# A change to a kernel

A Trainium2 kernel in raw Bass. Each change is traced through the code before it is run; then its result is given, and at the end why.

## The inputs

The reference program's inputs, by name, type and shape:

~~~text
x: float32 [8, 512, 512]
ctx_2048: float32 [8, 512, 1024]
mask_BxS2_fk1: float32 [8, 512]
L0_attn_pos: float32 [1023, 1, 512]
L0_attn_in_proj_weight: float32 [1536, 512]
L0_attn_in_proj_bias: float32 [1536]
L0_attn_pos_proj_weight: float32 [512, 512]
L0_attn_pos_proj_bias: float32 [512]
L0_attn_out_proj_weight: float32 [512, 512]
L0_attn_out_proj_bias: float32 [512]
L0_attn_r_w_bias: float32 [16, 32]
L0_attn_r_r_bias: float32 [16, 32]
L0_xattn_W_src: float32 [1024, 1024]
L0_xattn_b_src: float32 [1024]
L0_xattn_W_tgt: float32 [512, 512]
L0_xattn_b_tgt: float32 [512]
L0_xattn_W_out: float32 [512, 1024]
L0_xattn_b_out: float32 [512]
L0_ffn_w1: float32 [2048, 512]
L0_ffn_b1: float32 [2048]
L0_ffn_w2: float32 [512, 2048]
L0_ffn_b2: float32 [512]
~~~

## The kernel

This version passes the check below. Parts that the changes do not touch are left out, as marked.

~~~python
from contextlib import ExitStack
import concourse.bass as bass
from concourse import mybir
F32 = mybir.dt.float32
F16 = mybir.dt.float16
F8 = mybir.dt.float8e4
ALU = mybir.AluOpType
ACT = mybir.ActivationFunctionType
AX = mybir.AxisListType
P = 128
E = 512
KT = E // P
T = 8
B = 512
# ... lines 15 to 19 left out
NBATCH = 8
H2, D2 = 8, 64
DV = D2 + 1
# ... lines 23 to 27 left out
BQ, BO, BS, BG = 0, 3 * E, 4 * E, 4 * E + 2 * E
# ... lines 29 to 31 left out
class Sems:
    def __init__(self, nc, ctx):
        self.nc, self.ctx = nc, ctx
    def __call__(self, name):
        return self.ctx.enter_context(self.nc.semaphore(name))
def wait_from(eng, sem, value):
    if not isinstance(value, int) or value > 0:
        eng.wait_ge(sem, value)
def all_stored(sp, w):
    for i in range(2):
        sp.wait_ge(w.st_out[i], 16 * 2 * 8 * NBATCH // 2)
    for i in range(3):
        sp.wait_ge(w.x1_out[i], 16 * len(range(i, NB * T, 3)))
def stand_alone(eng, sem):
    eng.sem_inc(sem, 1)
def layer_norm_factors(pool, w, mv, vs, out, done, at):
    pool.tensor_tensor(vs[:, :], mv[:, 1:2], w.consts[:, 1:2], ALU.add).then_inc(done, 1)
    pool.wait_ge(done, at + 1)
    pool.tensor_tensor(out[:, 0:1], vs[:, :], w.consts[:, 0:1], ALU.pow).then_inc(done, 1)
    pool.wait_ge(done, at + 2)
    pool.tensor_tensor(out[:, 2:3], mv[:, 0:1], out[:, 0:1], ALU.mult).then_inc(done, 1)
    pool.wait_ge(done, at + 3)
    pool.tensor_tensor(out[:, 1:2], w.consts[:, 2:3], out[:, 2:3], ALU.subtract).then_inc(done, 1)
# ... lines 55 to 59 left out
def scale_rows(act, raw, step):
    act.activation(raw, raw, ACT.Copy, scale=WS).then_inc(step, 1)
def negated_high_rows(dve, rows, raw, step):
    dve.tensor_scalar(rows, raw, -1.0, None, ALU.mult).then_inc(step, 1)
def split_rows(dve, rows, raw, ident, step):
    dve.scalar_tensor_tensor(out=rows, in0=rows, scalar=ident[0:2, 1:2], in1=raw, op0=ALU.mult,
                             op1=ALU.add).then_inc(step, 1)
def prepare_a(nc, ctx, d, w):
    sb = lambda name, shape, dt: ctx.enter_context(nc.sbuf_tensor(name, shape, dt))
    sem = Sems(nc, ctx)
    win_n = sb("win_n", [P, 12, E], F32)
    wo_n, wp_n = w.q[:, 0:4, :], w.q[:, 4:8, :]
    wpT = w.k[:, 0:4, :]
    pos_n = sb("pos_n", [R, E], F32)
# ... lines 74 to 78 left out
    rww = sb("rww", [2, E], F32)
# ... lines 80 to 83 left out
    made, zeroed, scaled = sem("a_made"), sem("a_zeroed"), sem("a_scaled")
    loaded = {n: sem(f"a_ld_{n}") for n in ("win0", "win1", "win2", "wo", "wp", "small")}
    tr_filled, tr_hi, tr_lo = sem("a_tr_filled"), sem("a_tr_hi"), sem("a_tr_lo")
    pos_filled, pos_ready, pb_ready = sem("a_pos_filled"), sem("a_pos_ready"), sem("a_pb_ready")
    g_filled, g_hi, g_lo, step = sem("a_g_filled"), sem("a_g_hi"), sem("a_g_lo"), sem("a_step")
# ... lines 89 to 94 left out
    with nc.Block() as block:
        @block.sync
        def _(sp):
            sp.dma_start(wp_n[:, :, :], d.pos_w.rearrange("(o p) k -> p o k", p=P)).then_inc(loaded["wp"], 16)
            for i in range(3):
                sp.dma_start(win_n[:, 4 * i:4 * i + 4, :], d.in_w[i * E:(i + 1) * E, :].rearrange(
# ... lines 101 to 108 left out
        def _(act):
# ... lines 110 to 114 left out
            with nc.allow_non_contiguous_dma(reason="a bias as a column"):
                act.dma_start(bcols[:, 0, :], d.pos_b.rearrange("(o p) -> p o", p=P)).then_inc(loaded["small"], 16)
                act.dma_start(bcols[:, 1, :], d.in_b[0:E].rearrange("(o p) -> p o", p=P)).then_inc(loaded["small"], 16)
# ... lines 118 to 120 left out
            for n, (name, _, hi, lo) in enumerate(jobs):
                if n == POS_AT:
                    act.wait_ge(pos_filled, 1)
                    act.activation(posT[:, :, :], posb[:, 0:KT * R].rearrange("p (k r) -> p k r", k=KT),
                                   ACT.Copy).then_inc(pos_ready, 1)
# ... lines 126 to 128 left out
                if n == G_AT:
                    for i in range(2):
                        act.wait_ge(g_filled, i + 1)
                        act.activation(w.gT[0][:, 2 * i:2 * i + 2, :, :],
                                       gb[i][:, :].rearrange("p (k h r) -> p k h r", k=2, h=H1), ACT.Copy,
# ... lines 134 to 136 left out
                act.activation(hi, src, ACT.Copy, scale=1.0 if lo is None else WS).then_inc(tr_hi, 1)
        @block.gpsimd
        def _(pool):
# ... lines 140 to 145 left out
            pool.memset(w.rows[:, :], 0.0).then_inc(zeroed, 1)
# ... lines 147 to 188 left out
        def _(dve):
            def biases_and_projected_positions():
# ... lines 191 to 194 left out
                dve.tensor_tensor(raw[:, 0:E], raw[:, 0:E], rww[:, :], ALU.add).then_inc(step, 1)
                dve.wait_ge(pos_filled, 2)
                for q in range(4):
                    rows = slice(32 * q, 32 * q + 32)
                    dve.tensor_tensor(pb[rows, :, q, :], posb[rows, 256:256 + 4 * R].rearrange("p (o r) -> p o r", o=4),
                                      bcols[rows, 0, :].unsqueeze(2).to_broadcast([32, 4, R]),
# ... lines 201 to 203 left out
            def position_weights():
                dve.wait_ge(g_filled, 3)
                dve.tensor_scalar(raw[:, BG:NROW], g0b[0:2, 0:256], WS, None, ALU.mult).then_inc(step, 1)
                for n in range(2):
                    dve.wait_ge(g_hi, n + 1)
                    dve.scalar_tensor_tensor(
                        out=w.gT[1][:, 2 * n:2 * n + 2, :, :].rearrange("p k h r -> p (k h r)"), in0=gb[n][:, :],
                        scalar=WS, in1=w.gT[0][:, 2 * n:2 * n + 2, :, :].rearrange("p k h r -> p (k h r)"),
                        op0=ALU.mult, op1=ALU.subtract).then_inc(g_lo, 1)
                dve.wait_ge(step, 6)
                negated_high_rows(dve, w.rows[0:2, BG:NROW], raw[:, BG:NROW], step)
                dve.wait_ge(step, 7)
                split_rows(dve, w.rows[0:2, BG:NROW], raw[:, BG:NROW], w.ident, step)
            for n, (name, _, hi, lo) in enumerate(jobs):
                if n == POS_AT:
                    biases_and_projected_positions()
                if n == POS_AT + 3:
                    dve.wait_ge(scaled, 1)
                    dve.wait_ge(zeroed, 3)
                    negated_high_rows(dve, w.rows[0:2, 0:BG], raw[:, 0:BG], step)
                if n == POS_AT + 5:
                    dve.wait_ge(step, 4)
                    split_rows(dve, w.rows[0:2, 0:BG], raw[:, 0:BG], w.ident, step)
# ... lines 227 to 232 left out
                else:
                    dve.scalar_tensor_tensor(out=lo, in0=src, scalar=WS, in1=hi, op0=ALU.mult,
                                             op1=ALU.subtract).then_inc(tr_lo, 1)
RING = 3
QUARTERS = 8 * NBATCH
# ... lines 238 to 288 left out
def phase_a(nc, ctx, d, w):
    sb = lambda name, shape, dt: ctx.enter_context(nc.sbuf_tensor(name, shape, dt))
    sem = Sems(nc, ctx)
    pair = lambda name, shape: [sb(f"{name}_{x}", shape, F16) for x in ("hi", "lo")]
# ... lines 293 to 302 left out
    ctx1 = sb("ctx1", [P, E], F32)
    mx = ctx1[:, 0:T * H1]
    c1T = pair("c1T", [P, KT, P])
    x1 = [sb(f"x1_{i}", [P, E], F32) for i in range(3)]
    small = sb("small", [P, 42], F32)
    stats = [small[:, 6 * i:6 * i + 6] for i in range(3)]
    mv = [small[:, 18 + 2 * i:20 + 2 * i] for i in range(3)]
    rstd = [small[:, 24 + 3 * i:27 + 3 * i] for i in range(3)]
    mk = [small[:, 33 + 2 * i:35 + 2 * i] for i in range(2)]
    mks = [small[:, 37 + 2 * i:39 + 2 * i] for i in range(2)]
    vs = small[:, 41:42]
    bank = lambda name: ctx.enter_context(nc.psum_tensor(name, [P, 512], F32))
# ... lines 315 to 317 left out
    names = ("row_hi", "row_lo", "pj_filled", "pj_copied", "sm_filled", "sm_hi", "sm_lo", "om_filled", "om_used",
             "sc_prod", "sc_done", "av_prod", "av_half", "av_done", "probs", "exped", "ln_stats", "ln_mv", "ln_rstd",
             "ln_done", "mk_scaled")
    s = {n: sem("A_" + n) for n in names}
    turned = [sem(f"A_turned{i}") for i in range(RING)]
    res_ld = [sem(f"A_res_ld{i}") for i in range(3)]
    cn_ld, mk_ld = ([sem(f"A_{n}{i}") for i in range(2)] for n in ("cn_ld", "mk_ld"))
    ws_filled, ws_hi, ws_lo = (sem("A_ws_" + n) for n in ("filled", "hi", "lo"))
# ... lines 326 to 333 left out
    bank4 = lambda z: z[:, :].rearrange("p (j c) -> p j c", j=4)
    def ws_job(n):
        o, kk = n // 2, n % 2
        hi, lo = (z[:, 4 * kk:4 * kk + 4, o * P:(o + 1) * P] for z in w.wsT)
        return w.ws_n[o][:, kk * 512:(kk + 1) * 512], sm_b[n % 3], hi, lo
# ... lines 339 to 349 left out
    with nc.Block() as block:
        @block.sync
        def _(sp):
# ... lines 353 to 361 left out
            def turn(kind, i):
# ... lines 363 to 366 left out
                if kind == "o" and i:
                    sp.wait_ge(s["om_filled"], i)
# ... lines 369 to 378 left out
            def store_stage(n):
                sp.wait_ge(s["sm_lo"], n + 1)
                batch, hs, c = n // 8, (n % 8) // 4, n % 4
                for z in range(2):
                    if c < 2:
                        dst = kt_out[batch, z, :, 2 * c:2 * c + 2, hs * 256:(hs + 1) * 256]
                        src = stage[n % 2][z][:, :].rearrange("p (o s) -> p o s", o=2)
                    else:
                        dst = v_out[batch, z, 2 * hs + c - 2]
                        src = stage[n % 2][z][:, :]
                    sp.dma_start(dst, src).then_inc(st_out[n % 2], 16)
            def load_residual(n):
                if n >= 3:
                    sp.wait_ge(x1_out[n % 3], 16 * (n // 3))
                sp.dma_start(x1[n % 3][:, :], x_in[n // T, n % T]).then_inc(res_ld[n % 3], 16)
# ... lines 394 to 406 left out
            for g in range(plan.STEPS):
# ... lines 408 to 422 left out
                for n in plan.tiles(g - 1):
                    load_residual(n)
# ... lines 425 to 435 left out
        def _(pool):
# ... lines 437 to 442 left out
            def row_lo(kind, i):
                u = plan.use_no[kind, i]
                hi, lo = rows16[u % RING]
                pool.wait_ge(s["row_hi"], u + 1)
                pool.tensor_tensor(lo[:, :], row_source(kind, i), hi[:, :], ALU.subtract).then_inc(s["row_lo"], 1)
            def norm_factors(n):
                pool.wait_ge(s["ln_mv"], n + 1)
                layer_norm_factors(pool, w, mv[n % 3], vs, rstd[n % 3], s["ln_rstd"], 4 * n)
# ... lines 451 to 453 left out
            for g in range(plan.STEPS):
                for n in plan.tiles(g - 3):
                    norm_factors(n)
# ... lines 457 to 462 left out
        def _(pe):
# ... lines 464 to 471 left out
            def projection(kind, i):
                t, n = i % T, plan.pj_no[kind, i]
                if kind == "p":
                    rel = slice(T - 1 - t, 2 * T - 1 - t)
                    rhs = [z[:, :, :, rel] for z in w.gT]
                    bias = w.rows[:, BG:NROW].rearrange("p (h r) -> p h r", h=H1)[:, :, rel]
                    out = pj_b[n % 3][:, 0:P].rearrange("p (h r) -> p h r", h=H1)
                else:
                    a = "qkv".index(kind)
                    rhs = [z[:, :, a * E:(a + 1) * E] for z in w.winT]
                    bias, out = w.rows[:, a * E:(a + 1) * E], pj_b[n % 3][:, :]
# ... lines 483 to 489 left out
            def output_projection(n):
                wait_turned(pe, "o", n)
                if n >= 2:
                    pe.wait_ge(s["om_used"], n - 1)
# ... lines 494 to 497 left out
                pe.matmul(out, w.ones[:, 0:P], w.rows[:, BO:BS], start=False, stop=True).then_inc(s["om_filled"], 1)
            def context_products(n):
# ... lines 500 to 505 left out
                if c < 2:
                    for o in range(2):
                        rows = slice((2 * c + o) * P, (2 * c + o + 1) * P)
                        dst = out[:, o * 256:(o + 1) * 256]
                        for j in range(CT):
                            for m, (a, z) in enumerate(terms([z[:, j, rows] for z in w.wsT],
                                                             [z[:, j, :] for z in cT[buf]])):
                                pe.matmul(dst, a, z, start=(j == 0 and m == 0), stop=False)
                        mm = pe.matmul(dst, w.rows[:, BS + (2 * c + o) * P:BS + (2 * c + o + 1) * P],
                                       w.ones[:, 0:256], start=False, stop=True)
                else:
                    cols = slice((c - 2) * P, (c - 1) * P)
                    for j in range(CT):
                        for m, (a, z) in enumerate(terms([z[:, j, cols] for z in cT[buf]],
                                                         [z[:, j, E:2 * E] for z in w.wsT])):
                            pe.matmul(out[:, :], a, z, start=(j == 0 and m == 0), stop=False)
                    mm = pe.matmul(out[:, :], w.ones[:, 0:P], w.rows[:, BS + E:BS + 2 * E], start=False, stop=True)
# ... lines 523 to 537 left out
        def _(act):
            def row_hi(kind, i):
# ... lines 540 to 548 left out
                act.activation(rows16[u % RING][0][:, :], row_source(kind, i), ACT.Copy).then_inc(s["row_hi"], 1)
            def copy_projection(kind, i):
# ... lines 551 to 559 left out
                dst = {"q": q, "k": k, "v": v, "p": bd}[kind]
                src = pj_b[n % 3]
                src = src[:, 0:P].rearrange("p (h r) -> p h r", h=H1) if kind == "p" else src[:, :]
                act.activation(dst[:, t], src, ACT.Copy, scale=1.0 / WS).then_inc(s["pj_copied"], 1)
            def stage_hi(n):
# ... lines 565 to 571 left out
                act.activation(stage[n % 2][0][:, :], sm_b[n % 3][:, :], ACT.Copy, scale=scale).then_inc(s["sm_hi"], 1)
            def normalize(n):
                act.wait_ge(s["ln_rstd"], 4 * n + 4)
                f = rstd[n % 3]
# ... lines 576 to 580 left out
            def weights_hi(n):
                _, bank, hi, _ = ws_job(n)
                act.wait_ge(ws_filled, n + 1)
                act.activation(hi, bank4(bank), ACT.Copy, scale=WS).then_inc(ws_hi, 1)
            firsts = list(plan.first_uses)
            for use in firsts[:3]:
                row_hi(*use)
            for t in range(T):
                weights_hi(2 * t)
                weights_hi(2 * t + 1)
                for use in firsts[3 + t:4 + t]:
                    row_hi(*use)
                copy_projection("k", t)
            copy_projection("q", 0)
            for use in firsts[3 + T:]:
                row_hi(*use)
            for g in range(plan.STEPS):
                for use in plan.uses(g):
                    row_hi(*use)
# ... lines 600 to 608 left out
        def _(dve):
            def stage_lo(n):
                scale = mks[(n // 4) % 2][:, n % 4 - 2:n % 4 - 1] if n % 4 >= 2 else 1.0 / WS
                hi, lo = stage[n % 2]
                dve.wait_ge(s["sm_hi"], n + 1)
                dve.scalar_tensor_tensor(out=lo[:, :], in0=sm_b[n % 3][:, :], scalar=scale, in1=hi[:, :],
                                         op0=ALU.mult, op1=ALU.subtract).then_inc(s["sm_lo"], 1)
            def score_products(b, t):
# ... lines 617 to 623 left out
                dve.tensor_tensor(prod[:, :, :], q[:, t, :].unsqueeze(1).to_broadcast([P, T, E]), k[:, :, :],
# ... lines 625 to 630 left out
            def softmax(b):
# ... lines 632 to 643 left out
                dve.tensor_tensor(flat, flat, wide, ALU.subtract).then_inc(s["probs"], 1)
# ... lines 645 to 671 left out
            def residual_and_moments(n):
                i = n % 3
                dve.wait_ge(s["om_filled"], n + 1)
                dve.wait_ge(res_ld[i], 16 * (n // 3 + 1))
                dve.scalar_tensor_tensor(out=x1[i][:, :], in0=om_b[n % 2][:, :], scalar=1.0 / WS, in1=x1[i][:, :],
                                         op0=ALU.mult, op1=ALU.add).then_inc(s["om_used"], 1)
                dve.wait_ge(s["om_used"], n + 1)
                dve.bn_stats(stats[i][:, :], x1[i][:, :]).then_inc(s["ln_stats"], 1)
                dve.wait_ge(s["ln_stats"], n + 1)
                dve.bn_aggr(mv[i][:, :], stats[i][:, :]).then_inc(s["ln_mv"], 1)
            for n in range(16):
                _, bank, hi, lo = ws_job(n)
                dve.wait_ge(ws_hi, n + 1)
                dve.scalar_tensor_tensor(out=lo, in0=bank4(bank), scalar=WS, in1=hi, op0=ALU.mult,
                                         op1=ALU.subtract).then_inc(ws_lo, 1)
# ... lines 687 to 710 left out
def phase_b(nc, ctx, d, w):
    sb = lambda name, shape, dt: ctx.enter_context(nc.sbuf_tensor(name, shape, dt))
    sem = Sems(nc, ctx)
    pair = lambda name, shape: [sb(f"{name}_{x}", shape, F16) for x in ("hi", "lo")]
    wtT, wxT, w1T = pair("wtT", [P, KT, E]), pair("wxT", [P, 2 * KT, E]), pair("w1T", [P, KT, FF])
    w2T = sb("w2T", [P, FT, E], F8)
    rows_b = sb("rows_b", [P, E], F16)
    b2q = sb("b2q", [P, E], F16)
    b1, bt = sb("b1", [P, FT], F32), sb("bt", [P, 4], F32)
    ident16 = sb("ident16", [P, P], F16)
# ... lines 721 to 725 left out
    q1 = sb("q1", [P, H2, B], F16)
    q2 = sb("q2", [P, H2, B], F16)
    k2 = sb("k2", [P, H2, B], F16)
    k1 = sb("k1", [P, H2, B], F16)
    v_hi, v_lo = sb("v_hi", [P, 4, H2, DV], F16), sb("v_lo", [P, 4, E], F16)
    mz = sb("mz", [P, 8, DV], F16)
    mrow = sb("mrow", [P, B], F32)
    mneg = sb("mneg", [P, B], F32)
    mcol = sb("mcol", [P, 4], F32)
    mbias = sb("mbias", [P, 4], F32)
    junk = sb("junk", [P, B], F16)
    mx = sb("mxb", [P, 2, 4], F32)
    ph = pair("p", [P, 4, B])
    rden = sb("rden", [P, 2, 4], F32)
    oT = pair("oT", [P, KT, B])
    x2T = pair("x2T", [P, KT, B])
    hq = sb("hq", [P, FT, B], F8)
    w1_n = [z[:, 2 * i:2 * i + 2, :].rearrange("p a b -> p (a b)").bitcast(F32) for z in x2T for i in range(2)]
# ... lines 744 to 749 stand in the diff
    vs = sb("vsb", [P, 1], F32)
    bank = lambda name: ctx.enter_context(nc.psum_tensor(name, [P, 512], F32))
    st_b = [bank(f"b_st{i}") for i in range(2)]
    sx_b = [bank(f"b_sx{i}") for i in range(2)]
    ff_b = [bank(f"b_ff{i}") for i in range(2)]
    av_b, mr_b = bank("b_av"), bank("b_mr")
# ... lines 756 to 762 stand in the diff
             "w2_filled", "w2_done")
    s = {n: sem("B_" + n) for n in names}
# ... lines 765 to 770 stand in the diff
    x1_in = w.x1_d.rearrange("b (tt p) e -> b p tt e", p=P)
    k_in = w.kT_d.rearrange("b z (h d) s -> b z d h s", h=H2)
    v_in = w.v_d.rearrange("b z (st p) o -> b z p st o", p=P)
    m_col = d.mask.rearrange("b (st p) -> b p st", p=P)
    out_o = d.out.rearrange("b (tt p) e -> b tt p e", p=P)
    col = lambda z, i: z[:, :, i * P:(i + 1) * P]
    bank4 = lambda z: z[:, :].rearrange("p (j c) -> p j c", j=4)
    jobs = [(w.wt_n[:, o_, :], col(wtT[0], o_), col(wtT[1], o_)) for o_ in range(4)]
    jobs += [(w.wx_n[:, o_, k * 512:(k + 1) * 512], col(wxT[0][:, 4 * k:4 * k + 4, :], o_),
              col(wxT[1][:, 4 * k:4 * k + 4, :], o_)) for o_ in range(4) for k in range(2)]
    w2_dst = lambda n: col(w2T[:, 4 * (n % 4):4 * (n % 4) + 4, :], n // 4)
# ... lines 782 to 788 stand in the diff
                sp.dma_start(mrow[:, :], d.mask[b].unsqueeze(0).to_broadcast([P, B])).then_inc(s["m_ld"], 16)
                with nc.allow_non_contiguous_dma(reason="a mask as a column"):
                    sp.dma_start(mcol[:, :], m_col[b]).then_inc(s["m_ld"], 16)
# ... lines 792 to 797 stand in the diff
                    sp.wait_ge(s["av_filled"], 8 * b)
                    stand_alone(sp, alone["sp"])
                for st in range(4):
                    sp.dma_start(v_hi[:, st, :, 0:D2], v_in[b, 0][:, st, :].rearrange("p (h d) -> p h d", h=H2)
                                 ).then_inc(s["v_ld"], 16)
                sp.dma_start(v_lo[:, :, :], v_in[b, 1]).then_inc(s["v_ld"], 16)
            def load_x1(b):
                sp.wait_ge(s["xt_filled"], 4 * b)
                stand_alone(sp, alone["sp"])
                sp.dma_start(x1n[:, :, :], x1_in[b]).then_inc(w.x_ld, 16)
            def load_residual(b, tt, first):
                if not first:
                    sp.wait_ge(out_st[tt], 16 * b)
                    stand_alone(sp, alone["sp"])
                sp.dma_start(x2[:, tt, :], x1_in[b][:, tt, :]).then_inc(xr_ld[tt], 16)
            def queries(b, g):
                i, j = GROUPS[g]
                sp.wait_ge(s["q_lo"], 4 * b + j)
                stand_alone(sp, alone["sp"])
                for a in range(2):
                    rows, tiles = slice(a * D2, (a + 1) * D2), slice(i, j)
                    heads = slice(2 * i + a, 2 * j, 2)
                    for dst in (q1[0:D2, heads, :], q1[D2:2 * D2, heads, :]):
                        sp.dma_start(dst, qn[0][rows, tiles, :]).then_inc(qs_ld[g][a], 16)
                    sp.dma_start(q2[0:D2, heads, :], qn[1][rows, tiles, :]).then_inc(qs_ld[g][a], 16)
            def store(b, tt):
                sp.wait_ge(s["l3_done"], 4 * b + tt + 1)
                stand_alone(sp, alone["sp"])
                sp.dma_start(out_o[b, tt], x2[:, tt, :]).then_inc(out_st[tt], 16)
            def load_weights(n):
                if n >= 4:
                    sp.wait_ge(s["w1_filled"], n - 3)
                sp.dma_start(w1_n[n % 4], d.w1[n * P:(n + 1) * P, :]).then_inc(w1_ld[n % 4], 16)
                if n >= 4:
                    sp.wait_ge(s["w2_filled"], n - 3)
# ... lines 833 to 839 stand in the diff
                queries(0, g)
            for n in range(2, 4):
                load_weights(n)
            load_x1(1)
            sp.wait_ge(s["wq_filled"], 4)
            for tt in range(4):
# ... lines 846 to 867 stand in the diff
            for tt in range(4):
                sp.wait_ge(out_st[tt], 16 * NBATCH)
        @block.gpsimd
        def _(pool):
# ... lines 872 to 883 stand in the diff
                for j in range(4):
                    mm = pe.transpose(bank[:, j * P:(j + 1) * P], src[:, j * P:(j + 1) * P], w.ident[:, :])
                mm.then_inc(done, 1)
            def products(out, operands, bias, done, start=True):
                for n, (a, c) in enumerate(operands):
                    end = bias is None and done is not None and n == len(operands) - 1
                    mm = pe.matmul(out, a, c, start=(start and n == 0), stop=end)
                if bias is not None:
                    mm = pe.matmul(out, bias[0], bias[1], start=False, stop=True)
                if done is not None:
                    mm.then_inc(done, 1)
# ... lines 895 to 902 stand in the diff
                    pe.wait_ge(s["xt_lo"], 4 * b + 4)
                products(tq_b[i][:, :], [t for j in range(KT) for t in terms([col(z, i)[:, j] for z in wtT],
                                                                             [z[:, j, :] for z in x1T])][part],
                         None, s["q_filled"] if part.stop is None else None, start=part.start is None)
            def scores(b, h, half):
                for tt in (2 * half, 2 * half + 1):
                    if h or tt >= 2:
                        pe.wait_ge(s["sx_max"], 32 * b + 4 * h + tt - 1)
                    pe.matmul(sx_b[tt % 2][:, :], q1[:, h, tt * P:(tt + 1) * P], k1[:, h, :], start=True,
                              stop=True).then_inc(s["sx_filled"], 1)
            def maximum_row(b, h):
                pe.wait_ge(s["negm"], 8 * b + h + 1)
                for tt in range(4):
                    mm = pe.matmul(mr_b[0:DV, tt * P:(tt + 1) * P], mz[:, 4 * (h % 2) + tt, :], ident16[:, :],
                                   start=True, stop=True)
                mm.then_inc(s["mr_filled"], 1)
# ... lines 919 to 928 left out
            def values(b, h):
                pe.wait_ge(s["p_lo"], 16 * b + 2 * h + 2)
                if h:
                    pe.wait_ge(s["o_norm"], 8 * b + h)
                hi, lo = ph
                for tt in range(4):
                    dst = av_b[:, tt * DV:(tt + 1) * DV]
                    rows = slice(tt * P, (tt + 1) * P)
                    for st in range(4):
                        pe.matmul(dst, hi[:, st, rows], v_hi[:, st, h, :], start=(st == 0), stop=False)
                        pe.matmul(dst[:, 0:D2], hi[:, st, rows], v_lo[:, st, h * D2:(h + 1) * D2], start=False,
                                  stop=False)
                        mm = pe.matmul(dst, lo[:, st, rows], v_hi[:, st, h, :], start=False, stop=(st == 3))
# ... lines 942 to 949 left out
            def feed_forward1(b, f):
                if b is None:
                    return weight_transposes(f)
                if f == 0:
                    pe.wait_ge(s["x2t_lo"], 4 * b + 4)
                if f >= 2:
                    pe.wait_ge(s["relu"], 16 * b + f - 1)
                products(ff_b[f % 2][:, :], [t for j in range(KT) for t in terms([col(z, f)[:, j] for z in w1T],
                                                                                 [z[:, j, :] for z in x2T])],
                         None, s["f1_filled"])
            def feed_forward2(b, tt):
                if b is None:
                    return
                if tt == 0:
                    pe.wait_ge(s["relu"], 16 * b + 16)
                    stand_alone(pe, alone["pe"])
                if tt >= 2:
                    pe.wait_ge(s["f2_used"], 4 * b + tt - 1)
                    stand_alone(pe, alone["pe"])
                products(ff_b[tt % 2][:, :], [(col(hq, tt)[:, f], w2T[:, f, :]) for f in range(FT)],
                         None, s["f2_filled"])
            def output_x1(ff):
                for tt in range(4):
# ... lines 973 to 977 left out
                    products(om_b[tt][:, :], [t for j in range(KT) for t in terms([col(z, tt)[:, j] for z in x1T],
                                                                                  [z[:, j, :] for z in wxT])],
                             None, None)
            def heads(b, ff):
# ... lines 982 to 991 left out
                    transposed_scores(b, h, 0)
                    if h == 1:
                        pe.wait_ge(s["v_ld"], 80 * (b + 1))
                    if h:
                        values(b, h - 1)
                    if h + 1 < H2:
                        scores(b, h + 1, 1)
                    feed_forward1(ff, 2 * h + 1)
                    transposed_scores(b, h, 1)
                    if h + 1 < H2:
                        maximum_row(b, h + 1)
                        feed_forward1(ff, 2 * h + 2)
                feed_forward2(ff, 0)
                feed_forward2(ff, 1)
                if ff is None:
                    output_x1(ff)
# ... lines 1008 to 1021 stand in the diff
            def queries_and_first_scores(b, ff):
                for i in range(3):
                    queries(b, i)
                if ff is not None:
                    x2_transposes(ff)
                queries(b, 3, slice(None, 8))
                if ff is not None:
                    pe.wait_ge(s["x2t_lo"], 4 * ff + 2)
                pe.wait_ge(s["k_ld"], 48 * (b + 1))
                pe.wait_ge(qs_ld[0][0], 48 * (b + 1))
                scores(b, 0, 0)
                queries(b, 3, slice(8, None))
                scores(b, 0, 1)
            def x2_transposes(b):
                for tt in range(4):
                    pe.wait_ge(s["l2_done"], 4 * b + tt + 1)
                    transposes(om_b[tt], x2[:, tt, :], s["x2t_filled"])
# ... lines 1039 to 1050 left out
            with pe.Fori(0, NBATCH - 1) as b:
# ... lines 1052 to 1055 left out
            last = NBATCH - 1
            output_rest(last)
            x2_transposes(last)
            for f in range(FT):
                feed_forward1(last, f)
            for tt in range(4):
                feed_forward2(last, tt)
        @block.scalar
        def _(act):
            def hi(dst, src, filled, count, done, scale=1.0):
                act.wait_ge(filled, count)
                act.activation(dst, src, ACT.Copy, scale=scale).then_inc(done, 1)
            def maximum_row(b, h):
                act.wait_ge(s["mr_filled"], 8 * b + h + 1)
                act.activation(q2[D2:DV, h, :], mr_b[D2:DV, :], ACT.Copy).then_inc(s["mr_copied"], 1)
            def normalize(l, b, tt):
                act.wait_ge(s[l + "_rstd"], 4 * (4 * b + tt) + 4)
                f = rstd[tt + (4 if l == "l3" else 0)]
                act.activation(x2[:, tt, :], x2[:, tt, :], ACT.Identity, bias=f[:, 1:2],
                               scale=f[:, 0:1]).then_inc(s[l + "_done"], 1)
            def weights_high(n):
                hi(col(w1T[0], n), bank4(ff_b[n % 2]), s["w1_filled"], n + 1, s["w1_hi"], WS)
                act.wait_ge(s["w2_filled"], n + 1)
                act.activation(w2_dst(n), bank4(ff_b[1 - n % 2]), ACT.Copy, saturate=False).then_inc(s["w2_done"], 1)
            def relu(b, f):
                if b is None:
                    return weights_high(f)
                act.wait_ge(s["f1_filled"], 16 * b + f + 1)
                stand_alone(act, alone["act"])
                act.activation(hq[:, f, :], ff_b[f % 2][:, :], ACT.Relu, bias=b1[:, f:f + 1], scale=1.0 / WS,
                               saturate=False).then_inc(s["relu"], 1)
            def exponentials(b, h, half):
                for st in (2 * half, 2 * half + 1):
                    act.wait_ge(s["st_filled"], 32 * b + 4 * h + st + 1)
                    if h:
                        act.wait_ge(s["p_lo"], 16 * b + 2 * (h - 1) + half + 1)
                    act.activation(pf[:, st, :], st_b[st % 2][:, :], ACT.Exp, bias=mbias[:, st:st + 1],
                                   scale=D2 ** -0.5).then_inc(s["st_exp"], 1)
            def exponentials_high(b, h, half):
                if h:
                    act.wait_ge(s["av_filled"], 8 * b + h)
                part = slice(2 * half, 2 * half + 2)
                hi(ph[0][:, part, :], pf[:, part, :], s["st_exp"], 32 * b + 4 * h + 2 * half + 2, s["p_hi"])
# ... lines 1099 to 1104 stand in the diff
                relu(ff, 0)
                maximum_row(b, 0)
                for h in range(H2):
                    exponentials(b, h, 0)
                    exponentials_high(b, h, 0)
                    relu(ff, 2 * h + 1)
                    exponentials(b, h, 1)
                    if h + 1 < H2:
                        maximum_row(b, h + 1)
                    exponentials_high(b, h, 1)
                    if h + 1 < H2:
                        relu(ff, 2 * h + 2)
# ... lines 1117 to 1124 stand in the diff
            def x2_hi(b):
                for tt in range(4):
                    hi(col(x2T[0], tt), bank4(om_b[tt]), s["x2t_filled"], 4 * b + tt + 1, s["x2t_hi"])
            for z in range(2):
                act.dma_start(raw[z:z + 1, :], d.xout_b.rearrange("(a n) -> a n", a=1)).then_inc(s["rows_ld"], 16)
            act.dma_start(b2_n[:, :], d.b2.unsqueeze(0).to_broadcast([P, E])).then_inc(s["rows_ld"], 16)
            with nc.allow_non_contiguous_dma(reason="a bias as a column"):
                act.dma_start(b1[:, :], d.b1.rearrange("(o p) -> p o", p=P)).then_inc(s["cols_ld"], 16)
                act.dma_start(bt[:, :], d.tgt_b.rearrange("(o p) -> p o", p=P)).then_inc(s["cols_ld"], 16)
            for n, (_, high, _) in enumerate(jobs):
                hi(high, bank4(om_b[n % 4]), s["wq_filled"], n + 1, s["wq_hi"], WS)
            x1_hi(0)
            for i in range(4):
                queries_hi(0, i)
            act.wait_ge(s["cols_ld"], 32)
            act.wait_ge(s["rows_made"], 3)
            heads(0, None)
            with act.Fori(0, NBATCH - 1) as b:
                x1_hi(b + 1)
                for tt in range(3):
                    normalize("l2", b, tt)
                queries_hi(b + 1, 0)
                normalize("l2", b, 3)
# ... lines 1148 to 1152 left out
            last = NBATCH - 1
            for tt in range(4):
                normalize("l2", last, tt)
            x2_hi(last)
            for f in range(FT):
                relu(last, f)
            for tt in range(4):
                normalize("l3", last, tt)
        @block.vector
        def _(dve):
            def low(dst, bank, hi, done, count, out):
                dve.wait_ge(done, count)
                dve.tensor_tensor(dst, bank, hi, ALU.subtract).then_inc(out, 1)
            def weights_low(dst, bank, hi, done, count, out):
                dve.wait_ge(done, count)
                dve.scalar_tensor_tensor(out=dst, in0=bank4(bank), scalar=WS, in1=hi, op0=ALU.mult,
                                         op1=ALU.subtract).then_inc(out, 1)
            def w1_low(ff, n):
                if ff is None:
                    weights_low(col(w1T[1], n), ff_b[n % 2], col(w1T[0], n), s["w1_hi"], n + 1, s["w1_lo"])
            def moments(l, x, n, i):
                dve.bn_stats(stats[i % 4][:, :], x).then_inc(s[l + "_stats"], 1)
                dve.wait_ge(s[l + "_stats"], n + 1)
                stand_alone(dve, alone["dve"])
                dve.bn_aggr(mv[i][:, :], stats[i % 4][:, :]).then_inc(s[l + "_mv"], 1)
            def masks(b):
# ... lines 1179 to 1182 left out
                stand_alone(dve, alone["dve"])
                dve.tensor_scalar(mrow[:, :], mrow[:, :], 1.0 / WS, None, ALU.mult).then_inc(s["m_made"], 1)
            def queries_masked(b, i):
# ... lines 1186 to 1190 left out
                dve.scalar_tensor_tensor(out=qf[i % 2][:, :], in0=tq_b[i][:, :], scalar=bt[:, i:i + 1],
                                         in1=mrow[:, :], op0=ALU.add, op1=ALU.mult).then_inc(s["q_masked"], 1)
            def queries_low(b, i):
                low(qn[1][:, i, :], qf[i % 2][:, :], qn[0][:, i, :], s["q_hi"], 4 * b + i + 1, s["q_lo"])
            def maximum(b, h, half):
                for tt in (2 * half, 2 * half + 1):
# ... lines 1197 to 1199 left out
                    stand_alone(dve, alone["dve"])
# ... lines 1201 to 1206 left out
            def exponentials_low(b, h, half):
                part = slice(2 * half, 2 * half + 2)
                low(ph[1][:, part, :], pf[:, part, :], ph[0][:, part, :], s["p_hi"], 16 * b + 2 * h + half + 1,
                    s["p_lo"])
            def normalized(b, h):
# ... lines 1212 to 1215 left out
                dve.tensor_tensor(o[:, :, h * D2:(h + 1) * D2], av[:, :, 0:D2],
                                  rden[:, h % 2, :].unsqueeze(2).to_broadcast([P, 4, D2]),
                                  ALU.mult).then_inc(s["o_norm"], 1)
            def feed_forward_sum(b, tt):
# ... lines 1220 to 1229 left out
                moments("l3", x2[:, tt, :], n, 4 + tt)
            def heads(b, ff):
                w1_low(ff, 0)
                for h in range(H2):
                    if h + 1 < H2:
                        maximum(b, h + 1, 0)
                    if h:
                        normalized(b, h - 1)
                    if h + 1 < H2:
                        maximum(b, h + 1, 1)
                    exponentials_low(b, h, 0)
                    w1_low(ff, 2 * h + 1)
                    exponentials_low(b, h, 1)
                    if h + 1 < H2:
                        w1_low(ff, 2 * h + 2)
                feed_forward_sum(ff, 0)
                feed_forward_sum(ff, 1)
# ... lines 1247 to 1254 stand in the diff
                queries_masked(b, 1)
                queries_low(b, 1)
                queries_masked(b, 2)
                if ff is not None:
                    x2_low(ff)
                maximum(b, 0, 0)
                queries_low(b, 2)
                queries_masked(b, 3)
                maximum(b, 0, 1)
                queries_low(b, 3)
            def x1_low(b):
                for tt in range(4):
                    low(col(x1T[1], tt), bank4(tq_b[tt]), col(x1T[0], tt), s["xt_hi"], 4 * b + tt + 1, s["xt_lo"])
            def residual(b, tt):
                n = 4 * b + tt
                dve.wait_ge(s["om_filled"], n + 1)
                dve.wait_ge(xr_ld[tt], 16 * (b + 1))
                dve.scalar_tensor_tensor(out=x2[:, tt, :], in0=om_b[tt][:, :], scalar=1.0 / WS,
                                         in1=x2[:, tt, :], op0=ALU.mult, op1=ALU.add).then_inc(s["om_used"], 1)
                dve.wait_ge(s["om_used"], n + 1)
                moments("l2", x2[:, tt, :], n, tt)
            def x2_low(b):
                for tt in range(4):
                    low(col(x2T[1], tt), bank4(om_b[tt]), col(x2T[0], tt), s["x2t_hi"], 4 * b + tt + 1, s["x2t_lo"])
# ... lines 1279 to 1301 left out
            with dve.Fori(0, NBATCH - 1) as b:
# ... lines 1303 to 1308 left out
            last = NBATCH - 1
            for tt in range(4):
                residual(last, tt)
            x2_low(last)
            for tt in range(4):
                feed_forward_sum(last, tt)
class Names:
    pass
def decoder_layer(nc, d, stop_after=None):
    w = Names()
    w.x1_d = nc.dram_tensor("x1_scratch", [T, B, E], F32).ap() if stop_after is None else d.x1_d
    w.kT_d = nc.dram_tensor("kT_scratch", [NBATCH, 2, E, B], F16).ap() if stop_after is None else d.kT_d
    w.v_d = nc.dram_tensor("v_scratch", [NBATCH, 2, B, E], F16).ap() if stop_after is None else d.v_d
    with ExitStack() as both:
        keep = lambda ctx, name, shape, dt: ctx.enter_context(nc.sbuf_tensor(name, shape, dt))
        pair = lambda ctx, name, shape: [keep(ctx, f"{name}_{x}", shape, F16) for x in ("hi", "lo")]
        w.ident = keep(both, "ident", [P, P], F32)
        w.ones = keep(both, "ones", [P, 256], F16)
        w.consts = keep(both, "consts", [P, 5], F32)
        w.q = keep(both, "q", [P, T, E], F32)
        w.k = keep(both, "k", [P, T, E], F32)
        w.x1n = w.q[:, 0:4, :]
        w.wt_n, w.wx_n = w.q[:, 4:8, :], w.k[:, :, :].rearrange("p (o z) e -> p o (z e)", z=2)
        sem = Sems(nc, both)
        w.st_out, w.x1_out = ([sem(f"A_{n}{i}") for i in range(m)] for n, m in (("st_out", 2), ("x1_out", 3)))
        w.x_ld = sem("B_x_ld")
        w.b_ld = {n: sem("B_ld_" + n) for n in ("wt", "wx")} if stop_after is None else None
        with ExitStack() as a:
            w.winT = pair(a, "winT", [P, KT, 3 * E])
            w.woT = pair(a, "woT", [P, KT, E])
            w.wsT = pair(a, "wsT", [P, CT, 2 * E])
            w.gT = pair(a, "gT", [P, KT, H1, R])
            w.rows = keep(a, "rows", [P, NROW], F16)
            w.v = keep(a, "v", [P, T, E], F32)
            w.prod = keep(a, "prod", [P, T, E], F32)
# ... lines 1344 to 1346 left out
            w.xn = [keep(a, f"xn{i}", [P, E], F32) for i in range(2)]
# ... lines 1348 to 1362 left out
def kernel(**inputs):
# ... lines 1364 to 1374 left out
    d.out = nc.dram_tensor("out_0_dram", (T, B, E), F32, kind="ExternalOutput").ap()
    decoder_layer(nc, d)
    return _run(nc, [arrays], core_ids=[0]).results[0]["out_0_dram"]
~~~

## The check

Each version is built for the chip and then run in the instruction-level simulator with its race detector on. The run must end, and the outputs must be finite and agree with the reference within bounds. A version can fail by a data race, a semaphore race, a deadlock, NaN or inf, wrong values, a read of memory that it has not written, or a refusal by the build. The simulator fills memory that was never written with NaN and refuses most reads of bytes that still belong to an earlier tile. The race detector takes semaphore waits and drains, with what follows from them, as order. Queue order serves between TensorE's matmuls and transposes, except in the row-tile case below; on another engine it does not order a compute instruction's write after an earlier compute instruction's read, whatever the distance. It also counts as data races, when nothing orders them, two engines on one PSUM bank and 32-partition quadrant, reads included; two matmuls from different row tiles of one tiling mode into one bank and quadrant; and two Pool instructions in which different Q7 cores both read or both write the same 16 partitions, the cores being counted from each operand's start partition. A wait on an engine's compute instruction covers its earlier compute instructions. Most reads of SBUF or PSUM bytes last written under another tensor's name are refused, padding included.

## Change 1, to the kernel above

~~~diff
--- before.py
+++ after.py
@@ -744,6 +744,8 @@
     w2_n = [hq[:, 4 * i:4 * i + 4, :].rearrange("p a b -> p (a b)").bitcast(F32) for i in range(4)]
     raw, b2_n = [oT[i][0:(2, P)[i], 0:2, :].rearrange("p a b -> p (a b)").bitcast(F32) for i in range(2)]
     f16o = [sb(f"f16o{i}", [P, E], F16) for i in range(2)]
+    row_hi = [sb(f"row_hi{i}", [P, E], F16) for i in range(4)]
+    o_lo = [o[:, tt, :].bitcast(F16)[:, 0:E] for tt in range(4)]
     stats = [sb(f"statsb{i}", [P, 6], F32) for i in range(4)]
     mv = [sb(f"mvb{i}", [P, 2], F32) for i in range(8)]
     rstd = [sb(f"rstdb{i}", [P, 3], F32) for i in range(8)]
@@ -756,7 +758,7 @@
     tq_b, om_b = [*st_b, mr_b, av_b], [*sx_b, *ff_b]
     names = ("xt_filled", "xt_hi", "xt_lo", "q_filled", "q_masked", "q_hi", "q_lo", "m_made", "sx_filled", "sx_max",
              "negm", "mr_filled", "mr_copied", "st_filled", "st_exp", "p_hi", "p_lo", "av_filled", "o_rden",
-             "o_norm", "ot_filled", "ot_hi", "ot_lo", "om_filled", "om_used", "x2t_filled", "x2t_hi", "x2t_lo",
+             "o_norm", "o_row_hi", "o_row_lo", "om_filled", "om_used", "x2t_filled", "x2t_hi", "x2t_lo",
              "f1_filled", "relu", "f2_filled", "f2_used", "f2_sum", "l2_stats", "l2_mv", "l2_rstd", "l2_done",
              "l3_stats", "l3_mv", "l3_rstd", "l3_done", "m_ld", "k_ld", "v_ld",
              "rows_ld", "cols_ld", "made", "rows_made", "step", "wq_filled", "wq_hi", "wq_lo", "w1_filled", "w1_hi", "w1_lo",
@@ -765,6 +767,7 @@
     GROUPS = ((0, 1), (1, 2), (2, 4))
     qs_ld = [[sem(f"B_qs_ld{i}{a}") for a in range(2)] for i in range(len(GROUPS))]
     xr_ld = [sem(f"B_xr_ld{i}") for i in range(4)]
+    o_turned = [sem(f"B_o_turned{i}") for i in range(4)]
     out_st = [sem(f"B_out_st{i}") for i in range(4)]
     w1_ld, w2_ld = ([sem(f"B_{n}_ld{i}") for i in range(4)] for n in ("w1", "w2"))
     alone = {e: sem(f"B_alone_{e}") for e in ("sp", "dve", "pe", "act")}
@@ -782,7 +785,12 @@
     with nc.Block() as block:
         @block.sync
         def _(sp):
-            def load_heads(b, first):
+            def turn_output(b, tt):
+                sp.wait_ge(s["o_row_lo"], 4 * b + tt + 1)
+                stand_alone(sp, alone["sp"])
+                for dst, rows in ((oT[0], row_hi[tt][:, :]), (oT[1], o_lo[tt])):
+                    sp.dma_start_transpose(col(dst, tt), rows).then_inc(o_turned[tt], 16)
+            def load_keys(b, first):
                 if not first:
                     sp.wait_ge(s["p_lo"], 16 * b)
                     stand_alone(sp, alone["sp"])
@@ -792,6 +800,7 @@
                 sp.dma_start(k1[0:D2, :, :], k_in[b, 0]).then_inc(s["k_ld"], 16)
                 sp.dma_start(k1[D2:2 * D2, :, :], k_in[b, 1]).then_inc(s["k_ld"], 16)
                 sp.dma_start(k2[0:D2, :, :], k_in[b, 0]).then_inc(s["k_ld"], 16)
+            def load_values(b, first):
                 if first:
                     sp.wait_ge(s["made"], 1)
                 else:
@@ -833,7 +842,8 @@
                 sp.dma_start(w2_n[n % 4], d.w2[n // 4 * P:(n // 4 + 1) * P, n % 4 * 512:(n % 4 + 1) * 512]
                              ).then_inc(w2_ld[n % 4], 16)
             all_stored(sp, w)
-            load_heads(0, True)
+            load_keys(0, True)
+            load_values(0, True)
             for n in range(2):
                 load_weights(n)
             for g in range(len(GROUPS)):
@@ -846,22 +856,38 @@
                 load_residual(0, tt, True)
             for n in range(4, FT):
                 load_weights(n)
-            load_heads(1, False)
+            load_keys(1, False)
+            load_values(1, False)
+            for tt in range(4):
+                turn_output(0, tt)
             with sp.Fori(0, NBATCH - 2) as b:
                 for g in range(len(GROUPS)):
                     queries(b + 1, g)
                 load_x1(b + 2)
-                load_heads(b + 2, False)
+                load_keys(b + 2, False)
+                load_values(b + 2, False)
                 for tt in range(4):
+                    if tt < 2:
+                        store(b, tt)
+                    turn_output(b + 1, tt)
+                for tt in range(2):
+                    load_residual(b + 1, tt, False)
+                for tt in range(2, 4):
                     store(b, tt)
-                for tt in range(4):
+                for tt in range(2, 4):
                     load_residual(b + 1, tt, False)
             last = NBATCH - 1
             for g in range(len(GROUPS)):
                 queries(last, g)
             for tt in range(4):
+                if tt < 2:
+                    store(last - 1, tt)
+                turn_output(last, tt)
+            for tt in range(2):
+                load_residual(last, tt, False)
+            for tt in range(2, 4):
                 store(last - 1, tt)
-            for tt in range(4):
+            for tt in range(2, 4):
                 load_residual(last, tt, False)
             for tt in range(4):
                 store(last, tt)
@@ -872,12 +898,39 @@
             pool.memset(v_hi[:, :, :, D2:DV], 1.0).then_inc(s["made"], 1)
             pool.tensor_copy(ident16[:, :], w.ident[:, :]).then_inc(s["made"], 1)
             pool.memset(rows_b[:, :], 0.0).then_inc(s["made"], 1)
-            with pool.Fori(0, NBATCH) as b:
-                for l in ("l2", "l3"):
-                    for tt in range(4):
-                        pool.wait_ge(s[l + "_mv"], 4 * b + tt + 1)
-                        i = tt + (4 if l == "l3" else 0)
-                        layer_norm_factors(pool, w, mv[i], vs, rstd[i], s[l + "_rstd"], 4 * (4 * b + tt))
+            def norm_factors(l, b, tt):
+                pool.wait_ge(s[l + "_mv"], 4 * b + tt + 1)
+                i = tt + (4 if l == "l3" else 0)
+                layer_norm_factors(pool, w, mv[i], vs, rstd[i], s[l + "_rstd"], 4 * (4 * b + tt))
+            def output_lo(b, tt):
+                pool.wait_ge(s["o_row_hi"], 4 * b + tt + 1)
+                stand_alone(pool, alone["act"])
+                pool.tensor_tensor(o_lo[tt], o[:, tt, :], row_hi[tt][:, :], ALU.subtract).then_inc(s["o_row_lo"], 1)
+            for tt in range(4):
+                output_lo(0, tt)
+            with pool.Fori(0, NBATCH - 2) as b:
+                for tt in range(4):
+                    norm_factors("l2", b, tt)
+                for tt in range(2):
+                    norm_factors("l3", b, tt)
+                output_lo(b + 1, 0)
+                output_lo(b + 1, 1)
+                for tt in range(2, 4):
+                    output_lo(b + 1, tt)
+                    norm_factors("l3", b, tt)
+            last = NBATCH - 1
+            for tt in range(4):
+                norm_factors("l2", last - 1, tt)
+            for tt in range(2):
+                norm_factors("l3", last - 1, tt)
+            output_lo(last, 0)
+            output_lo(last, 1)
+            for tt in range(2, 4):
+                output_lo(last, tt)
+                norm_factors("l3", last - 1, tt)
+            for l in ("l2", "l3"):
+                for tt in range(4):
+                    norm_factors(l, last, tt)
         @block.tensor
         def _(pe):
             def transposes(bank, src, done):
@@ -895,8 +948,9 @@
             def x1_transposes(b, first):
                 pe.wait_ge(w.x_ld, 16 * (b + 1))
                 for tt in range(4):
-                    if not first:
-                        pe.wait_ge(s["ot_lo"], 4 * (b - 1) + tt + 1)
+                    if tt == 3 and not first:
+                        pe.wait_ge(s["o_norm"], 8 * b)
+                        stand_alone(pe, alone["pe"])
                     transposes(tq_b[tt], x1n[:, tt, :], s["xt_filled"])
             def queries(b, i, part=slice(None)):
                 if i == 0:
@@ -1008,14 +1062,12 @@
                 values(b, H2 - 1)
                 feed_forward2(ff, 2)
                 feed_forward2(ff, 3)
-                pe.wait_ge(s["o_norm"], 8 * b + 8)
-                for tt in range(4):
-                    transposes(tq_b[tt], o[:, tt, :], s["ot_filled"])
                 if ff is not None:
                     output_x1(ff)
             def output_rest(b):
-                pe.wait_ge(s["ot_lo"], 4 * b + 4)
                 for tt in range(4):
+                    pe.wait_ge(o_turned[tt], 32 * (b + 1))
+                    stand_alone(pe, alone["pe"])
                     products(om_b[tt][:, :], [t for j in range(KT) for t in terms(
                         [col(z, tt)[:, j] for z in oT], [z[:, KT + j, :] for z in wxT])],
                              (w.ones[:, 0:P], rows_b[:, :]), s["om_filled"], start=False)
@@ -1099,6 +1151,11 @@
             def x1_hi(b):
                 for tt in range(4):
                     hi(col(x1T[0], tt), bank4(tq_b[tt]), s["xt_filled"], 4 * b + tt + 1, s["xt_hi"])
+            def output_hi(b):
+                act.wait_ge(s["o_norm"], 8 * b + 8)
+                stand_alone(act, alone["act"])
+                for tt in range(4):
+                    act.activation(row_hi[tt][:, :], o[:, tt, :], ACT.Copy).then_inc(s["o_row_hi"], 1)
             def queries_hi(b, i):
                 hi(qn[0][:, i, :], qf[i % 2][:, :], s["q_masked"], 4 * b + i + 1, s["q_hi"])
             def heads(b, ff):
@@ -1117,8 +1174,7 @@
                 if ff is not None:
                     normalize("l3", ff, 0)
                     normalize("l3", ff, 1)
-                for tt in range(4):
-                    hi(col(oT[0], tt), bank4(tq_b[tt]), s["ot_filled"], 4 * b + tt + 1, s["ot_hi"])
+                output_hi(b)
                 if ff is not None:
                     normalize("l3", ff, 2)
                     normalize("l3", ff, 3)
@@ -1247,8 +1303,6 @@
                 normalized(b, H2 - 1)
                 feed_forward_sum(ff, 2)
                 feed_forward_sum(ff, 3)
-                for tt in range(4):
-                    low(col(oT[1], tt), bank4(tq_b[tt]), col(oT[0], tt), s["ot_hi"], 4 * b + tt + 1, s["ot_lo"])
             def queries_and_first_maximum(b, ff):
                 queries_masked(b, 0)
                 queries_low(b, 0)
~~~

### Trace

1. The diff, in order.
   - New `row_hi` (four [P,512] F16) and `o_lo[tt]`, an F16 view on the first 1024 bytes of each `o` row.
   - `ot_*` semaphores become `o_row_hi` and `o_row_lo`; new `o_turned[4]`.
   - SP: `turn_output`, a split `load_heads`, and a new order of stores, turns and residual loads.
   - Pool: `output_lo` mixed with the norm factors.
   - PE: `x1_transposes` loses its `ot_lo` wait and gains an `o_norm` wait at tt 3; the output transposes go; `output_rest` waits on `o_turned`.
   - ACT: `output_hi` replaces four `hi` calls.
   - DVE: four `low` calls go.

2. Space. `row_hi` adds 4 x 1024 = 4096 bytes per partition. Printed phase B tensors, with FT = 16: weights 65536; rows, biases and identity 3360; q1, q2, k1, k2 32768; v and mz 9296; mask buffers, junk and maxima about 5184; ph, rden, oT, x2T, hq about 32800; f16o, row_hi and statistics about 6404. The shared tensors add 33812. The sum is near 189200. Lines 721 to 725 are left out, so the total cannot be closed. If x1T, qn and qf (20480) are real buffers and x2, o, pf are views, it reaches about 209600 against about 212,800 usable. That is tight, and no printed line shows an overflow.

3. Operands. `output_lo` is a Pool `tensor_tensor`, F32 minus F16 into F16, all in SBUF, the same types as phase A's `row_lo`. Does writing over its own input break it? Element i is read at bytes 4i to 4i+3 and written at 2i to 2i+1, so a write only reaches inputs at or below i. Ascending order is safe. The tensor name is unchanged. The transposing DMAs read 2-byte data from SBUF, write SBUF on 128 partitions, and start at multiples of 1024 or 256 bytes. All are issued from SP, so the Trainium skill's warning on two transposing streams (DMA page) does not apply.

4. Data layout. `col(oT[0], tt)` is [P, 4, 128] and receives chunk j of the row transposed, the layout the PE transposes plus `bank4` gave. Hi is F16(o), lo is o minus hi, as before. The values agree.

5. Production chain, batch 0. DVE brings `o_norm` to 8. ACT waits `8 * b + 8` = 8, reads `o`, and raises `o_row_hi` to 1..4. Pool waits `4 * b + tt + 1`, so its in-place write of row tt follows ACT's read. SP waits `o_row_lo` 1..4. Both DMAs raise `o_turned[tt]` to 32, and PE waits `32 * (b + 1)` = 32. For b = 7 the values are 64, 32, 32 and 256. Two DMAs share a semaphore, but only the full sum is awaited, and the next pair is issued only after PE passed the last one (step 6).

6. Reuse in batch b+1. Can DVE overwrite `o` while a DMA still reads `o_lo`? `normalized(b+1, 0)` uses products that PE issues after `output_rest(b)`, which waited on all four `o_turned`. The same chain covers ACT's next write of `row_hi`, through `o_norm`. Can `turn_output(b+1)` overwrite `oT` before PE's reads finish? It follows `o_row_lo`, `o_row_hi`, `o_norm`, and so PE's later `values`. `raw` and `b2_n`, which alias `oT`, are setup data; their DVE use precedes `o_norm`.

7. Lost PE waits. `x1_transposes` now writes `tq_b[0..2]` = st0, st1, mr without a wait. st0 and st1 were last read by ACT exponentials of head 7; `values(b, 7)` already waited `p_lo` at 16b+16, which follows `p_hi` and those exponentials. The `mr_b` read by ACT `maximum_row` stands earlier on the same queue than that `p_hi`. `av_b` is read by DVE `normalized(…, 7)`; at tt 3 the wait `o_norm >= 8 * b` (8 for batch 1, 56 for batch 7) covers it. The bank conflicts are closed.

8. The wait removed before `output_x1`: does it expose `om_b`? For sx banks, `maximum_row(b, 7)` on PE waited `negm` at 8b+8, after the last maximum. For ff banks the old `o_norm` wait came before `feed_forward_sum(ff, 2)` on DVE, so it never protected them. That protection has to be in 973 to 977, left out and unchanged.

9. Lost ACT and DVE waits. ACT's next `exponentials(b+1, 0)` writes `pf` with no `p_lo` wait at h = 0. The new `o_norm` wait covers DVE's `exponentials_low(b, 7)`, which precedes `normalized(b, 7)`. ACT's next write of `ph[0]` needs PE's `values(b, 7)` done; `o_norm` follows `av_filled`, so it holds. ACT's write of `x1T` waits on `xt_filled`, later on PE than `output_x1`.

10. Pool order. First four `output_lo(0)`, then for b = 0..5: l2(b), l3(b) 0 and 1, lo(b+1) 0 and 1, lo 2, l3(b) 2, lo 3, l3(b) 3; then 6, then 7. Each `*_rstd` count is met in sequence: l2(6,3) is at 108, l3(7,3) at 124. ACT does l3 normalize 0 and 1, then `output_hi`, then 2 and 3; Pool's two l3 factors before lo match it. `vs` is rewritten only after `at + 2` was waited for. Every operand starts at partition 0.

11. SP order and deadlock. Loop b = 0 waits: q_lo, xt_filled 8, p_lo 32, av_filled 16, l3_done 1, o_row_lo 5, l3_done 2, o_row_lo 6, 7, 8, then residuals 0 and 1, stores 2 and 3, residuals 2 and 3. All occur by the end of heads(1, 0) without anything SP issues later. `turn_output(1, 3)` needs Pool past l3(0, 2), which needs PE's third product and DVE's sum, free of SP. b = 5 ends with turns of 6; the tail does 7. DVE's `residual(b+1, 0)` needs `o_turned` and `xr_ld`, both issued. No cycle.

12. `stand_alone(pool, alone["act"])` makes Pool increment a semaphore ACT also increments. Does a wait meet mixed increments? No printed line waits on any `alone` semaphore; they only carry the increment after a wait. No wait can be met wrongly.

13. Weighing. The riskiest new accesses are the in-place `o_lo` bytes and their DMA reads, closed by `pe.wait_ge(o_turned[tt], 32 * (b + 1))` ahead of the next heads. What remains is the unseen space total and the shared `alone["act"]`, which has no wait. The forecast is that the version passes.

Verdict before the run: it passes the check (chance of passing: 77 in 100).

### Result

The version passed the check.

## Why change 1 passed

A near version failed with a data race:

~~~text
PsumBankConflict: PSUM bank conflict (core 0): DVE READ(b_av) and the earlier PE WRITE(b_av) both use PSUM bank 6, partitions 0-31, and nothing orders them: the earlier instruction is PE instruction #5480 and engine DVE is only synchronized with PE instructions through #5464.
Prior Instruction I-10664 :  PE Matmult out=[dt.float32@b_av_set+384:[[512, 128], [1, 128]]] in=[dt.float32@ident_set:[[128, 128], [1, 128]], dt.float32@q_set+1920:[[4096, 128], [1, 128]]] start_tensor_calc=True stop_tensor_calc=True is_transpose=True tile_size=(128, 128) tile_position=(0, 0)  update:S[B_xt_filled]++1
[cut]
~~~

From that version to this one:

~~~diff
--- before.py
+++ after.py
@@ -949,4 +949,7 @@
                 pe.wait_ge(w.x_ld, 16 * (b + 1))
                 for tt in range(4):
+                    if tt == 3 and not first:
+                        pe.wait_ge(s["o_norm"], 8 * b)
+                        stand_alone(pe, alone["pe"])
                     transposes(tq_b[tt], x1n[:, tt, :], s["xt_filled"])
             def queries(b, i, part=slice(None)):
~~~

The weakest place is `b_av`, which is `tq_b[3]`. DVE `normalized(b, 7)` reads it after `values(b, 7)`, and the next batch's `x1_transposes` writes it at tt 3.

The old kernel had two guards: `pe.wait_ge(s["o_norm"], 8 * b + 8)` before the output transposes, and `ot_lo` before each bank's x1 transposes. The change removes both. In their place stands `pe.wait_ge(s["o_norm"], 8 * b)`: 8 in batch 1, 56 in batch 7. Each is the count after all eight heads of the previous batch.

The near version lacks exactly this wait. Its message names PE's transpose into `b_av_set+384`, updating `B_xt_filled`, against a DVE read of `b_av`. Nothing orders the pair. That the read is in `normalized(…, 7)` is likely, since the DVE instruction is not printed.

Banks 0 to 2 of `tq_b` need no such wait. `values(b, 7)` waits `p_lo` at 16b+16, which follows `p_hi` and ACT's last reads of the two `b_st` banks and `b_mr`.

The rule is the message's and the PSUM page's: two engines on one bank and quadrant need an order. In `oT`, `o_turned` at 32(b+1) awaits both DMAs' full increments, as the DMA page requires.

On a chip. No chip run of this version is shown, and a pass in the simulator leaves that open.

The trace in hindsight. The forecast was right. Step 7 decided it: it lists all four banks and closes `av_b` with the `o_norm` wait, 8 and 56, which recount correctly.

Step 2 is false: "rows, biases and identity 3360" is 2384 (1024 + 1024 + 64 + 16 + 256). So "near 189200" becomes 188184, and "about 209600" becomes 208664.

Step 2's total also rests on left-out lines 721 to 725, and step 8's `ff_b` protection on 973 to 977. Step 6's order of `output_rest(b)` rests partly on the unprinted loop body. The pass settles the space doubt, and for the simulator the `ff_b` doubt and the shared `alone["act"]`. Step 13 ranks `o_lo` as the riskiest access; the near version's run shows `b_av` broke without its wait.

To carry over. When a change removes a PSUM round trip between two phases, list each bank the next phase writes and find, for its last reader on another engine, the wait that still precedes that write.
